# A change to a kernel

A Trainium2 kernel in raw Bass for eight cores. Each change is traced through the code before it is run; then its result is given, and at the end why.

## The inputs

From the reference program:

~~~python
kernel_name = 'mk_sandwich_d1_jaxref_1024_826f98'
def setup_inputs(seed: int = 0):
    np.random.seed(seed)
    _w = jnp.asarray
    def _L0_attn_setup():
        import math
        import jax, jax.numpy as jnp
        import numpy as np
        N_HEAD = 16
        STEP_DIM = 4
        def _make_mask(T):
            m = jnp.tril(jnp.ones((T, T), dtype=jnp.float32))
            cols = jnp.arange(T)
            keep_col = cols % STEP_DIM != STEP_DIM - 1
            return m * keep_col[None, :].astype(jnp.float32)
        key = jax.random.key(seed)
        ks = jax.random.split(key, 9)
        B, T, C = (2, 2048, 1024)
        s = 1.0 / math.sqrt(C)
        return {'x': jax.random.normal(ks[0], (B, T, C), dtype=jnp.float32), 'Wq': jax.random.normal(ks[1], (C, C), dtype=jnp.float32) * s, 'bq': jnp.zeros((C,), dtype=jnp.float32), 'Wk': jax.random.normal(ks[2], (C, C), dtype=jnp.float32) * s, 'bk': jnp.zeros((C,), dtype=jnp.float32), 'Wv': jax.random.normal(ks[3], (C, C), dtype=jnp.float32) * s, 'bv': jnp.zeros((C,), dtype=jnp.float32), 'Wp': jax.random.normal(ks[4], (C, C), dtype=jnp.float32) * s, 'bp': jnp.zeros((C,), dtype=jnp.float32)}
    _L0_attn_in = _L0_attn_setup()
    def _L0_ffn_setup():
        import jax, jax.numpy as jnp
        import numpy as np
        NUM_OPS, B, T, D = (8, 8, 512, 1024)
        key = jax.random.key(seed)
        k1, k2, k3, k4 = jax.random.split(key, 4)
        x = jax.random.normal(k1, (B, T, D), dtype=jnp.float32)
        W = jax.random.normal(k2, (NUM_OPS, D, D), dtype=jnp.float32) * 0.02
        b = jnp.zeros((NUM_OPS, D), dtype=jnp.float32)
        logits = 0.001 * jax.random.normal(k3, (NUM_OPS,), dtype=jnp.float32)
        u = jax.random.uniform(k4, (NUM_OPS,), dtype=jnp.float32, minval=1e-06, maxval=1.0 - 1e-06)
        return {'x': x, 'W': W, 'b': b, 'logits': logits, 'u': u}
    _L0_ffn_in = _L0_ffn_setup()
    _d = {
        "L0_attn_x": _L0_attn_in["x"],
        "L0_attn_Wq": _L0_attn_in["Wq"],
        "L0_attn_bq": _L0_attn_in["bq"],
        "L0_attn_Wk": _L0_attn_in["Wk"],
        "L0_attn_bk": _L0_attn_in["bk"],
        "L0_attn_Wv": _L0_attn_in["Wv"],
        "L0_attn_bv": _L0_attn_in["bv"],
        "L0_attn_Wp": _L0_attn_in["Wp"],
        "L0_attn_bp": _L0_attn_in["bp"],
        "L0_ffn_W": _L0_ffn_in["W"],
        "L0_ffn_b": _L0_ffn_in["b"],
        "L0_ffn_logits": _L0_ffn_in["logits"],
        "L0_ffn_u": _L0_ffn_in["u"],
    }
    _x0 = _d["L0_attn_x"]
    _d["L0_attn_x"] = jax.random.normal(jax.random.fold_in(jax.random.key(seed), 1), (4, 4096, 1024), dtype=_x0.dtype)
    del _x0
    return _d
~~~

## The kernel

This version passes the check below. Parts that the changes do not touch are left out, as marked.

~~~python
import numpy as np
import ml_dtypes
import concourse.bass as bass
import concourse.mybir as mybir
from concourse.bass_utils import run_bass_kernel_spmd
from concourse.bass_core_rust import IndirectOffsetOnAxis
F32 = mybir.dt.float32
BF16 = mybir.dt.bfloat16
I32 = mybir.dt.int32
AF = mybir.ActivationFunctionType
ALU = mybir.AluOpType
AX = mybir.AxisListType
B, T, C, H, D = 4, 4096, 1024, 16, 64
KT = 3072
TQ = 2048
NT = 4
EPS = 1e-5
SBUF_LOW = 2176
SBUF_HIGH = 229368
LOG8 = float(np.log(8.0))
BAND = 86
N0 = [0, 84, 170, 256, 340, 426]
DIAG = [[0], [1], [2, 5], [3, 4]]
def host_masks(r):
    m = np.zeros((128, 6, BAND), dtype=np.float32)
    for j in range(6):
        key = 128 * j + np.arange(128)
        pos = 4 * (key // 3) + key % 3
        query = 2 * (N0[j] + np.arange(BAND)) + r
        m[:, j, :] = pos[:, None] <= query[None, :]
    return np.ascontiguousarray(m.reshape(128, 6 * BAND))
def steps_of(t):
    full = [[(c, 0, 512, 0)] for c in range(6 * t)]
    diag = []
    for js in DIAG:
        off, parts = 0, []
        for j in js:
            parts.append((6 * t + j, N0[j], 512 - N0[j], off))
            off += 512 - N0[j]
        diag.append(parts)
    return full + diag
STEPS = []
FIRST, LAST = [], []
# ... lines 44 to 48 left out
NP = len(STEPS) // 2
BASE = [FIRST[8 * t] for t in range(NT)]
COUNT = [LAST[8 * t + 7] + 1 - FIRST[8 * t] for t in range(NT)]
TAIL = [12, 13, 14, 15]
def masked(s):
    k, parts = STEPS[s]
    return parts[0][0] >= 6 * (k // 8)
def unit_us(u):
    return {"K": 1.32, "Q": 1.73, "V": 1.73, "N": 0.4, "C": 0.2, "O": 1.73, "F": 1.73}[u[0]]
def proj_units(n):
    q = [("Q", n, e) for e in range(8)]
    k0, k1 = [[("K", g, e) for e in range(8)] for g in (2 * n, 2 * n + 1)]
    v0, v1 = [[("V", g, sc, eh) for sc in range(3) for eh in range(2)] for g in (2 * n, 2 * n + 1)]
    k0 = k0[:3] + [("N", "Q", n, 0)] + k0[3:6] + [("N", "Q", n, 1)] + k0[6:]
    v0 = v0[:3] + [("N", "K", 2 * n, 0)] + v0[3:5] + [("N", "K", 2 * n, 1)] + v0[5:]
    v1 = v1[:2] + [("N", "K", 2 * n + 1, 0)] + v1[2:4] + [("N", "K", 2 * n + 1, 1)] + v1[4:] + [("C", n)]
    return q + k0 + v0 + k1 + v1
def lead_units():
    t = [("T", i) for i in range(10)]
    k0, k1 = [[("K", g, e) for e in range(8)] for g in (0, 1)]
    q = [("Q", 0, e) for e in range(8)]
    v0, v1 = [[("V", g, sc, eh) for sc in range(3) for eh in range(2)] for g in (0, 1)]
    nk, nq = [("N", "K", g, h) for g in range(2) for h in range(2)], [("N", "Q", 0, h) for h in range(2)]
    out = t[:3] + k0[:4] + t[3:4] + k0[4:6] + t[4:5] + k0[6:] + t[5:6] + k1[:3] + nk[:1] + k1[3:] + nk[1:2]
    out += v0[:2] + t[6:7] + nk[2:3] + v0[2:4] + t[7:8] + nk[3:] + v0[4:] + t[8:9] + v1[:2] + t[9:]
    out += q + v1[2:3] + nq[:1] + v1[3:4] + nq[1:] + v1[4:5] + [("C", 0)] + v1[5:]
    return out
def post_units():
    o = [[("O", s, eh) for eh in range(2)] for s in range(16)]
    f = [[("F", s, eh) for eh in range(2)] for s in range(16)]
    mid = o[0] + o[1]
    for s in range(2, 12):
        mid += o[s] + f[s - 2]
    mid += f[10] + f[11]
    return mid
# ... lines 84 to 96 left out
def whole(u):
    return (u, 0, 8 if u[0] in "KQVOF" else 1)
def step_us(s):
    return sum(w for _, _, w, _ in STEPS[s][1]) / 512
# ... lines 101 to 113 left out
def token_tiles():
    def kv(g):
        return [("kv", 384 * g + 128 * i, g % 2, 128 * i) for i in range(3)]
    def qt(n):
        return [("q", 512 * n + 128 * i, 2, 128 * i) for i in range(4)]
    out = kv(0) + kv(1) + qt(0)
    for n in range(1, 4):
        out += qt(n) + kv(2 * n) + kv(2 * n + 1)
    return out
TILES = token_tiles()
Q_TILE = [6, 10, 20, 30]
KV_TILE = [0, 3, 14, 17, 24, 27, 34, 37]
# ... lines 126 to 170 left out
        elif u[0] in "KQ":
# ... lines 172 to 242 left out
        by, late = (sp, 1.35) if k < 31 else (act, 1.0)
# ... lines 244 to 274 left out
PE_Q, DVE_Q, ACT_Q, POOL_Q, SP_Q = make_order()
def numbers(queue, *kinds):
    out = {}
    for _, kind, key in queue:
        if kind in kinds:
            out[key] = len(out) + 1
    return out
UNITS = [part[0] for _, kind, part in PE_Q if kind == "unit" and part[1] == 0]
UNIT_N = {u: i + 1 for i, u in enumerate(UNITS)}
LEAD = len(lead_units()) - 10
def bank_number(u):
    return (UNIT_N[u] - 1) % (4 if UNIT_N[u] <= LEAD else 2)
def banks_before():
    last, out = {}, {}
    for u in UNITS:
        if bank_number(u) in last:
            out[u] = last[bank_number(u)]
        last[bank_number(u)] = u
    return out
BEFORE = banks_before()
EVD_N = numbers(DVE_Q, "evict")
EVA_N = numbers(ACT_Q, "evict")
SQ_N = numbers(DVE_Q, "square")
SQUARES = list(SQ_N)
NORM_N = numbers(DVE_Q, "norm")
MASK_N = numbers(POOL_Q, "mask")
ZADD_N = numbers(DVE_Q, "zadd")
FADD_N = numbers(DVE_Q, "fadd")
BROWS = 16
def build_nc():
    nc = bass.Bass("TRN2", target_bir_lowering=False, dynamic_dma_scratch_size=2048)
    xq_d = nc.dram_tensor("xq", [TQ, C], F32, kind="ExternalInput").ap()
    xkv_d = nc.dram_tensor("xkv", [KT, C], F32, kind="ExternalInput").ap()
    wq_d = nc.dram_tensor("wq", [C, C], F32, kind="ExternalInput").ap()
    wk_d = nc.dram_tensor("wk", [C, C], F32, kind="ExternalInput").ap()
    wv_d = nc.dram_tensor("wv", [C, C], F32, kind="ExternalInput").ap()
    wp_d = nc.dram_tensor("wp", [C, C], F32, kind="ExternalInput").ap()
    bq_d = nc.dram_tensor("bq", [128, 8], F32, kind="ExternalInput").ap()
    bk_d = nc.dram_tensor("bk", [128, 8], F32, kind="ExternalInput").ap()
    bv_d = nc.dram_tensor("bv", [1, C], F32, kind="ExternalInput").ap()
    bp_d = nc.dram_tensor("bp", [1, C], F32, kind="ExternalInput").ap()
    wf_d = nc.dram_tensor("wf", [8 * C, C], F32, kind="ExternalInput").ap()
    bf_d = nc.dram_tensor("bf", [8, C], F32, kind="ExternalInput").ap()
    lu_d = nc.dram_tensor("lu", [1, 16], F32, kind="ExternalInput").ap()
    mk_d = nc.dram_tensor("mk", [128, 6 * BAND], F32, kind="ExternalInput").ap()
    out_d = nc.dram_tensor("out", [TQ, C], F32, kind="ExternalOutput").ap()
    zscr_d = nc.dram_tensor("zscr", [32, C], F32, kind="Internal").ap()
# ... lines 322 to 330 left out
    cf[:, 0:8] = 8 - np.arange(8)[None, :]
    cf[:, 8:16] = 128 * np.arange(8)[None, :] + part[:, None]
    for j in range(8):
        cf[:, 16 + j] = part // 32 == j % 4
# ... lines 335 to 337 left out
    def sb(name, shape, dt):
        size = int(np.prod(shape[1:])) * (2 if dt == BF16 else 4)
        place[name] = top[0]
        top[0] += (size + 31) // 32 * 32
        assert top[0] <= SBUF_HIGH
        return nc.alloc_sbuf_tensor_at(name, shape, dt, offset=place[name])
    def over(name, shape, dt, home, skip=0):
        return nc.alloc_sbuf_tensor_at(name, shape, dt, offset=place[home] + skip)
    Ksb = sb("Ksb", [128, 8, 8, 384], BF16)
    Vsb = sb("Vsb", [128, 24, C], BF16)
    QY = sb("QY", [128, NT, 8, 512], BF16)
    wkb = sb("wkb", [128, 8, C], BF16)
    wqb = sb("wqb", [128, 8, C], BF16)
    wvb = sb("wvb", [128, 8, C], BF16)
    Pr = sb("Pr", [128, 4, 2, 512], BF16)
    fmA = sb("fmA", [128, 8, 384], BF16)
# ... lines 354 to 381 left out
    gsc = sb("gsc", [128, 28], F32)
    gcol = sb("gcol", [128, 8], I32)
    gidx = sb("gidx", [128, 1], I32)
    xs_in = [over(f"xin{i}", [128, C], F32, "Vsb", 18 * 2048 + 4096 * i) for i in range(3)]
    fmQ = over("fmQ", [128, 8, 512], BF16, "Ksb", 6 * 6144)
    xs_lead = xs_in + [over(f"xq{i}", [128, C], F32, "QY", 8192 + 4096 * i) for i in range(6)] + [over("xz", [128, C], F32, "zb")]
    tok = [over(f"tok{i}", [128, C], BF16, "Ksb", 6 * 6144 + 8192 + 2048 * i) for i in range(2)]
    wpb = over("wpb", [128, 8, C], BF16, "wqb")
    wfb = over("wfb", [128, 8, C], BF16, "wkb")
    bpb = over("bpb", [128, C], F32, "wvb")
    bfb = over("bfb", [128, C], F32, "wvb", 4096)
    zf = over("zf", [128, C], F32, "wvb", 8192)
    ff = over("ff", [128, C], F32, "wvb", 12288)
    xr = [over(f"xr{i}", [128, C], F32, "fmA", 4096 * i) for i in range(3)] + [over("xr3", [128, C], F32, "ksq")]
    ln3 = over("ln3", [128, C], BF16, "bvb")
    ln3T = [over("ln3Ta", [128, 8, 128], BF16, "bvb", 2048), ln3Tb]
    brow = [over(f"brow{i}", [128, C], BF16, "QY", 2048 * i) for i in range(2)]
    bsel = over("bsel", [128, 128], BF16, "QY", 4096)
    tst = over("tst", [128, 4, 64], F32, "QY", 4608)
    brest = [over(f"brest{i}", [128, C], F32, "QY", 8192 + 4096 * i) for i in range(2)]
    tfo = [yev, zev, zb]
    ln3t = [ln3, over("ln3t", [128, C], BF16, "wvb", 8192)]
    fm = [fmA, fmB, fmQ]
    sps = [nc.alloc_psum_tensor(f"sps{i}", [128, 2, 512], F32) for i in range(2)]
    yzs = nc.alloc_psum_tensor("yz", [128, 2, 512], F32)
    yps, zps = yzs[:, 0, :], yzs[:, 1, :]
    pjs = nc.alloc_psum_tensor("pj", [128, 2, 512], F32)
    pj = [pjs[:, i, :] for i in range(2)]
    tail_ps = [pjs[:], sps[0][:], sps[1][:], yzs[:]]
    lead_banks = pj + [yps, zps]
    def bank(u):
        return lead_banks[bank_number(u)]
    def sem(name):
        return nc.alloc_semaphore(name=name)
    s_lead = [sem(f"s_lead{i}") for i in range(10)]
    s_tok = [sem(f"s_tok{i}") for i in range(3)]
    s_turnin = sem("s_turnin")
    s_feat = sem("s_feat")
    s_cbf = sem("s_cbf")
    s_const = sem("s_const")
    s_lu = sem("s_lu")
    s_bv = sem("s_bv")
    s_w = {(n, h): sem(f"s_{n}{h}") for n in ("wk", "wq", "wv", "wp") for h in range(2)}
# ... lines 425 to 465 left out
    s_zroot = sem("s_zroot")
    s_x1 = sem("s_x1")
    s_xbn = sem("s_xbn")
    s_xstat = sem("s_xstat")
    s_xlog = sem("s_xlog")
    s_xroot = sem("s_xroot")
    s_ln3 = sem("s_ln3")
    s_turn = [sem(f"s_turn{i}") for i in range(2)]
    s_fadd = sem("s_fadd")
    s_fbn = sem("s_fbn")
# ... lines 476 to 478 left out
    s_fin = sem("s_fin")
    s_done = sem("s_done")
    s_brow = sem("s_brow")
    s_ot = sem("s_ot")
    s_ft = sem("s_ft")
    s_tzbn = sem("s_tzbn")
    s_tzst = sem("s_tzst")
    s_tzlog = sem("s_tzlog")
    s_tzroot = sem("s_tzroot")
    s_tx = sem("s_tx")
    s_txbn = sem("s_txbn")
    s_txst = sem("s_txst")
    s_txlog = sem("s_txlog")
    s_txroot = sem("s_txroot")
    s_tln = sem("s_tln")
    s_tfbn = sem("s_tfbn")
    s_tfst = sem("s_tfst")
    s_tflog = sem("s_tflog")
    s_tfroot = sem("s_tfroot")
    s_tfin = sem("s_tfin")
    s_tscale = sem("s_tscale")
    s_tsum = sem("s_tsum")
    s_tdone = sem("s_tdone")
    s_out = [sem(f"s_out{i}") for i in range(4)]
    def evicted(u):
        if u[0] in "KQV":
            return (s_eva, EVA_N[u]) if u in EVA_N else (s_evd, EVD_N[u])
        if u[0] == "N":
            return s_norm, NORM_N[u]
        if u[0] == "C":
            return s_cmax, u[1] + 1
        return (s_zadd, ZADD_N[u[1:]]) if u[0] == "O" else (s_fadd, FADD_N[u[1:]])
    def fm_view(i):
        _, _, slot, col = TILES[i]
        return fm[slot][:, :, col:col + 128]
    def x_of(i):
        return xs_lead[i] if i < 10 else xs_in[i % 3]
    def turn_bank(i):
        return sps[i % 2][:, (i // 2) % 2, :].bitcast(BF16).rearrange("p (c f) -> p c f", c=8)
    def tensor_engine():
        PE = nc.tensor
        def wait_tiles(first, count):
            if first < 10:
                PE.wait_ge(s_feat, first + count)
            else:
                for i in (first + count - 2, first + count - 1):
                    PE.wait_ge(s_fm[i % 2], 16 * (i // 2 - 4))
        def turnin(i):
            PE.wait_ge(s_apply, i + 1)
            if i >= 4:
                PE.wait_ge(s_feat, i - 3)
            for c in range(8):
                mm = PE.transpose(turn_bank(i)[:, c, :], tok[i % 2][:, 128 * c:128 * c + 128], cbf[:, 160:288])
            mm.then_inc(s_turnin, 1)
        def unit(part):
            u, c0, c1 = part
            n = UNIT_N[u]
            ps = bank(u)
            if u in BEFORE and c0 == 0:
                free_sem, free_n = evicted(BEFORE[u])
                PE.wait_ge(free_sem, free_n)
            if u[0] == "K":
# ... lines 541 to 543 left out
                for c in range(c0, c1):
                    if (g, e) == (0, 0) and c % 4 == 0:
                        PE.wait_ge(s_w["wk", c // 4], 16)
                    mm = PE.matmul(ps[:, 0:384], wkb[:, c, 128 * e:128 * e + 128], fm[g % 2][:, c, :],
                                   start=(c == 0), stop=(c == 7))
            elif u[0] == "Q":
# ... lines 550 to 552 left out
                for c in range(c0, c1):
                    if t == 0 and e == 0 and c % 4 == 0:
                        PE.wait_ge(s_w["wq", c // 4], 16)
                    mm = PE.matmul(ps[:], wqb[:, c, 128 * e:128 * e + 128], fmQ[:, c, :],
                                   start=(c == 0), stop=(c == 7))
            elif u[0] == "V":
                _, g, sc, eh = u
                for c in range(c0, c1):
                    if (g, sc, eh) == (0, 0, 0) and c % 4 == 0:
                        PE.wait_ge(s_w["wv", c // 4], 16)
                    mm = PE.matmul(ps[:], fm[g % 2][:, c, 128 * sc:128 * sc + 128],
                                   wvb[:, c, 512 * eh:512 * eh + 512], start=(c == 0), stop=(c == 7))
            elif u[0] == "N":
                w = 384 if u[1] == "K" else 512
                PE.wait_ge(s_sq, SQ_N[u])
                for j in range(4):
                    mm = PE.matmul(ps[32 * j:32 * j + 32, 0:w], cbf[:, 0:32], ksq[:, w * j:w * j + w],
                                   start=True, stop=True, tile_position=(0, 32 * j))
            elif u[0] == "C":
                PE.wait_ge(s_bnd, 4 * (u[1] + 1))
# ... lines 573 to 583 left out
            else:
                _, s, eh = u
                if eh == 0 and c0 == 0:
                    PE.wait_ge(s_turn[s % 2], 16 * (s // 2 + 1))
                for c in range(c0, c1):
                    if s == 0 and eh == 0:
# ... lines 590 to 592 left out
            if c1 == whole(u)[2]:
                mm.then_inc(s_unit, 1)
        def qk(m):
            for s in (2 * m, 2 * m + 1):
# ... lines 597 to 602 left out
                for c, n0, w, off in parts:
# ... lines 604 to 606 left out
                    mm = PE.matmul(sps[s % 2][:, 1, off:off + w], Ksb[64:128, g, hp, kc:kc + 128],
                                   QY[64:128, t, hp, n0:n0 + w], start=True, stop=True, tile_position=(64, 0))
                mm.then_inc(s_qk, 1)
        def qk_ready(t):
            for u in (("K", 2 * t, 7), ("K", 2 * t + 1, 7), ("Q", t, 7)):
                ev_sem, ev_n = evicted(u)
                PE.wait_ge(ev_sem, ev_n)
# ... lines 614 to 640 left out
        def rowsum(m):
# ... lines 642 to 645 left out
            if first and k < 8:
                for hd in range(2):
                    PE.matmul(zps[64 + 32 * hd:96 + 32 * hd, :], cbf[:, 320:352], Pr[:, 2 * m % 4, hd, :],
                              start=True, stop=False, tile_position=(0, 64 + 32 * hd))
            for i in range(len(STEPS[2 * m][1])):
                for a in range(2):
                    _, n0, w, off = STEPS[2 * m + a][1][i]
                    for hd in range(2):
                        j = 32 * (2 * a + hd)
                        mm = PE.matmul(zps[j:j + 32, n0:n0 + w], cbf[:, 288:320], Pr[:, (2 * m + a) % 4, hd, off:off + w],
                                       start=first and not (a == 1 and k < 8), stop=final and off > 0, tile_position=(0, j))
            mm.then_inc(s_pv, 1)
        def tail_begin(s, eh):
            bank = tail_ps[s - 12][:, eh, :]
            PE.matmul(bank, bsel[:], brow[0][:, 512 * eh:512 * eh + 512], start=True, stop=False)
            for c in range(7):
                PE.matmul(bank, QY[:, 3, c, 128 * (s - 12):128 * (s - 11)],
                          wpb[:, c, 512 * eh:512 * eh + 512], start=False, stop=False)
        def tail_end(s, eh):
            PE.matmul(tail_ps[s - 12][:, eh, :], QY[:, 3, 7, 128 * (s - 12):128 * (s - 11)],
                      wpb[:, 7, 512 * eh:512 * eh + 512], start=False, stop=True).then_inc(s_ot, 1)
        def tail_o(s):
            if s == 12:
# ... lines 669 to 671 left out
                    ev_sem, ev_n = evicted(u)
                    PE.wait_ge(ev_sem, ev_n)
            if s == 13:
                PE.wait_ge(s_exp, 2 * NP - 1)
            if s == 14:
                PE.wait_ge(s_exp, 2 * NP)
            if s == 15:
                PE.wait_ge(s_ycopy, 32)
                PE.wait_ge(s_zcopy, 32)
            tail_begin(s, 0)
            if s < 15:
                tail_begin(s, 1)
            else:
                PE.wait_ge(s_ynorm, 32)
                for r in (12, 13, 14):
                    tail_end(r, 0)
                    tail_end(r, 1)
                tail_end(15, 0)
                tail_begin(15, 1)
                tail_end(15, 1)
        def tail_f(s):
            PE.wait_ge(s_turn[s % 2], 16 * (s // 2 + 1))
            for eh in range(2):
                bank = tail_ps[s - 12][:, eh, :]
                PE.matmul(bank, bsel[:], brow[1][:, 512 * eh:512 * eh + 512], start=True, stop=False)
                for c in range(8):
                    mm = PE.matmul(bank, ln3T[s % 2][:, c, :], wfb[:, c, 512 * eh:512 * eh + 512],
                                   start=False, stop=(c == 7))
                mm.then_inc(s_ft, 1)
        PE.wait_ge(s_cbf, 16)
        for _, kind, key in PE_Q:
            if kind == "unit":
                unit(key)
            elif kind == "turnin":
                turnin(key)
            elif kind == "qk":
                qk(key)
            elif kind == "pv":
                pv(key)
                rowsum(key)
            elif kind == "tailo":
                tail_o(key)
            else:
                tail_f(key)
    def vector_engine():
        V = nc.vector
        def stats(i):
            x, st = x_of(i), lnst[:, i % 2, :]
            if i < 10:
                V.wait_ge(s_lead[i], 16)
            else:
                V.wait_ge(s_tok[i % 3], 16 * ((i - 10) // 3 + 1))
            V.bn_stats(out=st[:, 0:6], in_=x[:, 0:512]).then_inc(s_bn, 1)
            V.bn_stats(out=st[:, 6:12], in_=x[:, 512:1024]).then_inc(s_bn, 1)
            V.wait_ge(s_bn, 2 * i + 2)
            V.bn_aggr(out=st[:, 12:14], in_=st[:, 0:12]).then_inc(s_stat, 1)
        def apply(i):
            st = lnst[:, i % 2, :]
            V.wait_ge(s_rstd, i + 1)
            if i >= 12:
                V.wait_ge(s_fm[i % 2], 16 * (i // 2 - 5))
            elif i >= 2:
                V.wait_ge(s_turnin, i - 1)
            V.tensor_scalar(out=tok[i % 2][:], in0=x_of(i)[:], scalar1=st[:, 12:13], scalar2=st[:, 15:16],
                            op0=ALU.subtract, op1=ALU.mult).then_inc(s_apply, 1)
        def evict(u):
            ps = bank(u)
            V.wait_ge(s_unit, UNIT_N[u])
            if u[0] == "V":
# ... lines 741 to 745 left out
            elif u[0] == "K":
                _, g, e = u
                V.tensor_scalar(out=Ksb[:, g, e, :], in0=ps[:, 0:384], scalar1=bkc[:, e:e + 1], scalar2=None,
                                op0=ALU.add).then_inc(s_evd, 1)
            else:
                _, t, e = u
                V.tensor_scalar(out=QY[:, t, e, :], in0=ps[:], scalar1=bqc[:, e:e + 1], scalar2=None,
                                op0=ALU.add).then_inc(s_evd, 1)
        def square(u):
            _, what, n, half = u
            ev_sem, ev_n = evicted((what, n, 4 * half + 3))
            V.wait_ge(ev_sem, ev_n)
            if SQ_N[u] > 1:
                V.wait_ge(s_unit, UNIT_N[SQUARES[SQ_N[u] - 2]])
            if what == "K":
                src = Ksb[:, n, 4 * half:4 * half + 4, :].rearrange("p e f -> p (e f)")
                V.tensor_tensor(out=ksq[:, 0:1536], in0=src, in1=src, op=ALU.mult).then_inc(s_sq, 1)
            else:
                src = QY[:, n, 4 * half:4 * half + 4, :].rearrange("p e f -> p (e f)")
                V.tensor_tensor(out=ksq[:], in0=src, in1=src, op=ALU.mult).then_inc(s_sq, 1)
        def norm(u):
            _, what, n, half = u
            ps = bank(u)
            V.wait_ge(s_unit, UNIT_N[u])
            if what == "K":
                V.reduce_max(out=nkm[:, half, n:n + 1], in_=ps[:, 0:384], axis=AX.X).then_inc(s_norm, 1)
            else:
                V.reduce_max(out=nqm[:, half:half + 1], in_=ps[:], axis=AX.X).then_inc(s_norm, 1)
        def bound(n):
            V.wait_ge(s_norm, max(NORM_N["N", "K", 2 * n + 1, 1], NORM_N["N", "Q", n, 1]))
            V.reduce_max(out=dgt[:, 0:2], in_=nkm[:, :, 0:2 * n + 2], axis=AX.X).then_inc(s_bnd, 1)
            V.wait_ge(s_bnd, 4 * n + 1)
            V.tensor_tensor(out=dgt[:, 2:4], in0=dgt[:, 0:2], in1=nqm[:], op=ALU.mult).then_inc(s_bnd, 1)
            V.wait_ge(s_bnd, 4 * n + 2)
            for h in range(2):
                V.tensor_scalar(out=prodm[:, 4 * h:4 * h + 4], in0=cfs[:, 16 + 4 * h:20 + 4 * h],
                                scalar1=dgt[:, 2 + h:3 + h], scalar2=None, op0=ALU.mult).then_inc(s_bnd, 1)
        def cmax(n):
            V.wait_ge(s_unit, UNIT_N["C", n])
            V.tensor_scalar(out=cc[:], in0=bank(("C", n))[:, 0:8], scalar1=1e-12, scalar2=None,
                            op0=ALU.max).then_inc(s_cmax, 1)
        def negate(n):
            V.wait_ge(s_croot, n + 1)
            V.tensor_scalar(out=negc[:, 8 * n:8 * n + 8], in0=cc[:], scalar1=0.5, scalar2=-1.0,
                            op0=ALU.add, op1=ALU.mult).then_inc(s_negc, 1)
        def select():
            V.wait_ge(s_gum, 2)
# ... lines 793 to 798 left out
            V.wait_ge(s_sel, 3)
            V.tensor_tensor(out=gsc[:, 0:8], in0=gsc[:, 9:17], in1=cfs[:, 0:8], op=ALU.mult).then_inc(s_sel, 1)
            V.wait_ge(s_sel, 4)
            V.reduce_max(out=gsc[:, 17:18], in_=gsc[:, 0:8], axis=AX.X).then_inc(s_sel, 1)
            V.wait_ge(s_sel, 5)
            V.tensor_scalar(out=gsc[:, 18:19], in0=gsc[:, 17:18], scalar1=-1024.0, scalar2=8192.0,
                            op0=ALU.mult, op1=ALU.add).then_inc(s_sel, 1)
            V.tensor_scalar(out=gidx[:], in0=gsc[:, 17:18], scalar1=-1.0, scalar2=8.0,
                            op0=ALU.mult, op1=ALU.add).then_inc(s_sel, 1)
            V.wait_ge(s_sel, 6)
            V.tensor_scalar(out=gcol[:], in0=cfs[:, 8:16], scalar1=gsc[:, 18:19], scalar2=None,
                            op0=ALU.add).then_inc(s_sel, 1)
        def ycopy(k):
            V.wait_ge(s_pv, LAST[k] + 1)
            if k >= 2:
                V.wait_ge(s_ynorm, k - 1)
            V.tensor_copy(out=yev[:, k % 2, :], in_=yps[:]).then_inc(s_ycopy, 1)
            V.tensor_copy(out=zev[:, k % 2, :], in_=zps[:]).then_inc(s_zcopy, 1)
        def zinv(k):
            V.wait_ge(s_zrow[k % 2], 32 * (k // 2 + 1))
            V.tensor_tensor(out=zi[:, k % 2, 0, :], in0=zr[:, k % 2, 0, :], in1=zr[:, k % 2, 1, :],
                            op=ALU.add).then_inc(s_zsum, 1)
            V.wait_ge(s_zsum, k + 1)
            V.reciprocal(out=zi[:, k % 2, 1, :], in_=zi[:, k % 2, 0, :]).then_inc(s_zinv, 1)
        def ynorm(k):
            t, hp = k // 8, k % 8
            V.wait_ge(s_zback[k % 2], 32 * (k // 2 + 1))
            V.tensor_tensor(out=QY[:, t, hp, :], in0=yev[:, k % 2, :], in1=zb[:, k % 2, :],
                            op=ALU.mult).then_inc(s_ynorm, 1)
        def zadd(key):
            s, eh = key
            u = ("O", s, eh)
            if u == ("O", 0, 0):
                V.wait_ge(s_bp, 16)
            V.wait_ge(s_unit, UNIT_N[u])
            if s > 0:
                V.wait_ge(s_x1, 2 * s - 1)
                V.wait_ge(s_zbn, 2 * s - 1 + eh)
            V.tensor_tensor(out=zf[:, 512 * eh:512 * eh + 512], in0=bank(u),
                            in1=bpb[:, 512 * eh:512 * eh + 512], op=ALU.add).then_inc(s_zadd, 1)
        def zstat(s):
            st = zst[:, s % 2, :]
            for eh in range(2):
                V.wait_ge(s_zadd, ZADD_N[s, eh])
                V.bn_stats(out=st[:, 6 * eh:6 * eh + 6], in_=zf[:, 512 * eh:512 * eh + 512]).then_inc(s_zbn, 1)
            V.wait_ge(s_zbn, 2 * s + 2)
            V.bn_aggr(out=st[:, 12:14], in_=st[:, 0:12]).then_inc(s_zstat, 1)
        def x1(s):
            st, xt = zst[:, s % 2, :], xst[:, s % 2, :]
            V.wait_ge(s_zroot, s + 1)
            V.wait_ge(s_res[s % 4], 16 * (s // 4 + 1))
            V.scalar_tensor_tensor(out=xr[s % 4][:], in0=zf[:], scalar=st[:, 15:16], in1=xr[s % 4][:],
                                   op0=ALU.mult, op1=ALU.add).then_inc(s_x1, 1)
            V.tensor_tensor(out=sml[:, s % 4, 0:1], in0=st[:, 12:13], in1=st[:, 15:16], op=ALU.mult).then_inc(s_x1, 1)
            V.wait_ge(s_x1, 2 * s + 1)
            for eh in range(2):
                V.bn_stats(out=xt[:, 6 * eh:6 * eh + 6], in_=xr[s % 4][:, 512 * eh:512 * eh + 512]).then_inc(s_xbn, 1)
            V.wait_ge(s_xbn, 2 * s + 2)
            V.bn_aggr(out=xt[:, 12:14], in_=xt[:, 0:12]).then_inc(s_xstat, 1)
        def layer3(s):
            xt = xst[:, s % 2, :]
            V.wait_ge(s_xroot, s + 1)
            if s > 0:
                V.wait_ge(s_turn[(s - 1) % 2], 16 * ((s - 1) // 2 + 1))
            V.tensor_scalar(out=ln3[:], in0=xr[s % 4][:], scalar1=xt[:, 12:13], scalar2=xt[:, 15:16],
                            op0=ALU.subtract, op1=ALU.mult).then_inc(s_ln3, 1)
        def fadd(key):
            s, eh = key
            u = ("F", s, eh)
            if u == ("F", 0, 0):
                V.wait_ge(s_bf, 16)
            V.wait_ge(s_unit, UNIT_N[u])
            if s > 0:
                V.wait_ge(s_fin, 2 * s - 1)
            V.tensor_tensor(out=ff[:, 512 * eh:512 * eh + 512], in0=bank(u),
                            in1=bfb[:, 512 * eh:512 * eh + 512], op=ALU.add).then_inc(s_fadd, 1)
        def fstat(s):
            st = fst[:, s % 2, :]
            for eh in range(2):
                V.wait_ge(s_fadd, FADD_N[s, eh])
                V.bn_stats(out=st[:, 6 * eh:6 * eh + 6], in_=ff[:, 512 * eh:512 * eh + 512]).then_inc(s_fbn, 1)
            V.wait_ge(s_fbn, 2 * s + 2)
            V.bn_aggr(out=st[:, 12:14], in_=st[:, 0:12]).then_inc(s_fstat, 1)
        def final(s):
            st, x = fst[:, s % 2, :], xr[s % 4]
            V.wait_ge(s_froot, s + 1)
            V.scalar_tensor_tensor(out=x[:], in0=ff[:], scalar=st[:, 15:16], in1=x[:],
                                   op0=ALU.mult, op1=ALU.add).then_inc(s_fin, 1)
            V.scalar_tensor_tensor(out=sml[:, s % 4, 1:2], in0=st[:, 12:13], scalar=st[:, 15:16],
                                   in1=sml[:, s % 4, 0:1], op0=ALU.mult, op1=ALU.add).then_inc(s_fin, 1)
            V.wait_ge(s_fin, 2 * s + 2)
            V.tensor_scalar(out=x[:], in0=x[:], scalar1=sml[:, s % 4, 1:2], scalar2=None,
                            op0=ALU.subtract).then_inc(s_done, 1)
        def tail_z(s):
            j = s - 12
            for eh in range(2):
                V.wait_ge(s_ot, 2 * j + eh + 1)
                V.bn_stats(out=tst[:, j, 6 * eh:6 * eh + 6], in_=tail_ps[j][:, eh, :]).then_inc(s_tzbn, 1)
            V.wait_ge(s_tzbn, 2 * j + 2)
            V.bn_aggr(out=tst[:, j, 12:14], in_=tst[:, j, 0:12]).then_inc(s_tzst, 1)
        def tail_x(s):
            j = s - 12
            x, st = xr[s % 4][:].rearrange("p (a f) -> p a f", a=2), tst[:, j, :]
            V.wait_ge(s_tzroot, j + 1)
            V.wait_ge(s_res[s % 4], 16 * (s // 4 + 1))
            V.scalar_tensor_tensor(out=x, in0=tail_ps[j], scalar=st[:, 15:16], in1=x,
                                   op0=ALU.mult, op1=ALU.add).then_inc(s_tx, 1)
            V.tensor_tensor(out=st[:, 48:49], in0=st[:, 12:13], in1=st[:, 15:16], op=ALU.mult).then_inc(s_tx, 1)
            V.wait_ge(s_tx, 2 * j + 1)
            for eh in range(2):
                V.bn_stats(out=st[:, 16 + 6 * eh:22 + 6 * eh], in_=x[:, eh, :]).then_inc(s_txbn, 1)
            V.wait_ge(s_txbn, 2 * j + 2)
            V.bn_aggr(out=st[:, 28:30], in_=st[:, 16:28]).then_inc(s_txst, 1)
            V.wait_ge(s_txst, 2 * j + 1)
            V.tensor_scalar(out=st[:, 49:50], in0=st[:, 28:29], scalar1=-1.0, scalar2=None,
                            op0=ALU.mult).then_inc(s_txst, 1)
        def tail_fs(s):
            j = s - 12
            for eh in range(2):
                V.wait_ge(s_ft, 2 * j + eh + 1)
                V.bn_stats(out=tst[:, j, 32 + 6 * eh:38 + 6 * eh], in_=tail_ps[j][:, eh, :]).then_inc(s_tfbn, 1)
            V.wait_ge(s_tfbn, 2 * j + 2)
            V.bn_aggr(out=tst[:, j, 44:46], in_=tst[:, j, 32:44]).then_inc(s_tfst, 1)
        def tail_last(s):
            j, x = s - 12, xr[s % 4]
            V.wait_ge(s_tfroot, 3 * j + 1)
            for eh in range(2):
                half = x[:, 512 * eh:512 * eh + 512]
                V.scalar_tensor_tensor(out=half, in0=tail_ps[j][:, eh, :], scalar=tst[:, j, 47:48], in1=half,
                                       op0=ALU.mult, op1=ALU.add).then_inc(s_tfin, 1)
        for _, kind, key in DVE_Q:
            if kind == "fixed":
                V.memset(cst[:, 0:1], EPS).then_inc(s_fixed, 1)
                V.memset(cst[:, 1:2], -LOG8).then_inc(s_fixed, 1)
            elif kind == "select":
                V.wait_ge(s_const, 48)
                select()
# ... lines 936 to 961 left out
            elif kind == "x1":
                x1(key)
            elif kind == "ln3":
                layer3(key)
            elif kind == "fadd":
# ... lines 967 to 979 left out
    def scalar_engine():
        A = nc.scalar
        def rstd(i):
            st = lnst[:, i % 2, :]
            A.wait_ge(s_stat, i + 1)
            A.activation(out=st[:, 14:15], in_=st[:, 13:14], func=AF.Ln, bias=cst[:, 0:1],
                         scale=1.0).then_inc(s_logv, 1)
            A.wait_ge(s_logv, i + 1)
            A.activation(out=st[:, 15:16], in_=st[:, 14:15], func=AF.Exp, scale=-0.5).then_inc(s_rstd, 1)
        def feature(i):
            A.wait_ge(s_turnin, i + 1)
            A.activation(out=fm_view(i), in_=turn_bank(i), func=AF.Copy).then_inc(s_feat, 1)
        def zroot(s):
            st = zst[:, s % 2, :]
            A.wait_ge(s_zstat, s + 1)
            A.activation(out=st[:, 14:15], in_=st[:, 13:14], func=AF.Ln, bias=cst[:, 0:1],
                         scale=1.0).then_inc(s_zlog, 1)
            A.wait_ge(s_zlog, s + 1)
            A.activation(out=st[:, 15:16], in_=st[:, 14:15], func=AF.Exp, scale=-0.5).then_inc(s_zroot, 1)
        def x1root(s):
            st = xst[:, s % 2, :]
            A.wait_ge(s_xstat, s + 1)
            A.activation(out=st[:, 14:15], in_=st[:, 13:14], func=AF.Ln, bias=cst[:, 0:1],
                         scale=1.0).then_inc(s_xlog, 1)
            A.wait_ge(s_xlog, s + 1)
            A.activation(out=st[:, 15:16], in_=st[:, 14:15], func=AF.Exp, scale=-0.5).then_inc(s_xroot, 1)
        def froot(s):
            st = fst[:, s % 2, :]
            A.wait_ge(s_fstat, s + 1)
            A.activation(out=st[:, 14:15], in_=st[:, 13:14], func=AF.Ln, bias=cst[:, 0:1],
                         scale=1.0).then_inc(s_flog, 1)
            A.wait_ge(s_flog, s + 1)
            A.activation(out=st[:, 15:16], in_=st[:, 14:15], func=AF.Exp, scale=-0.5).then_inc(s_froot, 1)
        def evict(u):
            ps = bank(u)
            if u == ("K", 0, 0):
                A.wait_ge(s_const, 48)
            A.wait_ge(s_unit, UNIT_N[u])
            if u[0] == "K":
                _, g, e = u
                A.activation(out=Ksb[:, g, e, :], in_=ps[:, 0:384], func=AF.Identity,
                             bias=bkc[:, e:e + 1], scale=1.0).then_inc(s_eva, 1)
            else:
                _, t, e = u
                A.activation(out=QY[:, t, e, :], in_=ps[:], func=AF.Identity,
                             bias=bqc[:, e:e + 1], scale=1.0).then_inc(s_eva, 1)
        def croot(n):
            A.wait_ge(s_cmax, n + 1)
            A.activation(out=cc[:], in_=cc[:], func=AF.Ln).then_inc(s_clog, 1)
            A.wait_ge(s_clog, n + 1)
            A.activation(out=cc[:], in_=cc[:], func=AF.Exp, scale=0.5, bias=cst[:, 1:2]).then_inc(s_croot, 1)
        def exp(s):
            k, parts = STEPS[s]
            wide = sum(w for _, _, w, _ in parts)
            if s == 2 * FIRST[k] and k % 8 == 0:
                A.wait_ge(s_negc, k // 8 + 1)
            A.wait_ge(s_qk, s + 1)
            if s >= 4:
                A.wait_ge(s_pv, s // 2 - 1)
            A.activation(out=Pr[:, s % 4, :, 0:wide], in_=sps[s % 2][:, :, 0:wide], func=AF.Exp,
                         bias=negc[:, k:k + 1], scale=0.125).then_inc(s_exp, 1)
        def tail_zroot(s):
            st = tst[:, s - 12, :]
            A.wait_ge(s_tzst, s - 11)
            A.activation(out=st[:, 14:15], in_=st[:, 13:14], func=AF.Ln, bias=cst[:, 0:1],
                         scale=1.0).then_inc(s_tzlog, 1)
            A.wait_ge(s_tzlog, s - 11)
            A.activation(out=st[:, 15:16], in_=st[:, 14:15], func=AF.Exp, scale=-0.5).then_inc(s_tzroot, 1)
        def tail_ln(s):
            j, st = s - 12, tst[:, s - 12, :]
            A.wait_ge(s_txst, 2 * j + 2)
            A.activation(out=st[:, 30:31], in_=st[:, 29:30], func=AF.Ln, bias=cst[:, 0:1],
                         scale=1.0).then_inc(s_txlog, 1)
            A.wait_ge(s_txlog, j + 1)
            A.activation(out=st[:, 31:32], in_=st[:, 30:31], func=AF.Exp, scale=-0.5).then_inc(s_txroot, 1)
            A.wait_ge(s_txroot, 2 * j + 1)
            A.activation(out=st[:, 50:51], in_=st[:, 49:50], func=AF.Identity,
                         scale=st[:, 31:32]).then_inc(s_txroot, 1)
            if s == 13:
                A.wait_ge(s_x1, 23)
            else:
                A.wait_ge(s_turn[(s - 2) % 2 if s > 12 else 1], 16 * (6 if s == 12 else (s - 2) // 2 + 1))
            A.wait_ge(s_txroot, 2 * j + 2)
            A.activation(out=ln3t[s % 2][:], in_=xr[s % 4][:], func=AF.Identity, bias=st[:, 50:51],
                         scale=st[:, 31:32]).then_inc(s_tln, 1)
        def tail_froot(s):
            j, st = s - 12, tst[:, s - 12, :]
            A.wait_ge(s_tfst, j + 1)
            A.activation(out=st[:, 46:47], in_=st[:, 45:46], func=AF.Ln, bias=cst[:, 0:1],
                         scale=1.0).then_inc(s_tflog, 1)
            A.wait_ge(s_tflog, j + 1)
            A.activation(out=st[:, 47:48], in_=st[:, 46:47], func=AF.Exp, scale=-0.5).then_inc(s_tfroot, 1)
            A.wait_ge(s_tfroot, 3 * j + 1)
            A.activation(out=st[:, 51:52], in_=st[:, 44:45], func=AF.Identity, bias=st[:, 48:49],
                         scale=st[:, 47:48]).then_inc(s_tfroot, 1)
            A.wait_ge(s_tfroot, 3 * j + 2)
            A.activation(out=st[:, 52:53], in_=st[:, 51:52], func=AF.Identity, scale=-1.0).then_inc(s_tfroot, 1)
        def tail_scale(s):
            j = s - 12
            A.wait_ge(s_tfroot, 3 * j + 3)
            for eh in range(2):
                A.activation(out=tfo[j][:, eh, :], in_=tail_ps[j][:, eh, :], func=AF.Identity,
                             bias=tst[:, j, 52:53], scale=tst[:, j, 47:48]).then_inc(s_tscale, 1)
        def tail_out(s):
            j, x = s - 12, xr[s % 4]
            A.wait_ge(s_tfroot, 3 * j + 3)
            for eh in range(2):
                half = x[:, 512 * eh:512 * eh + 512]
                A.wait_ge(s_tfin, eh + 1)
                A.activation(out=half, in_=half, func=AF.Identity, bias=tst[:, j, 52:53],
                             scale=1.0).then_inc(s_tdone, 1)
        for _, kind, key in ACT_Q:
            if kind == "warm":
                A.wait_ge(s_fixed, 2)
                A.activation(out=gt[:, 0:1], in_=cst[:, 0:1], func=AF.Ln).then_inc(s_warm, 1)
            elif kind == "feature":
                feature(key)
            elif kind == "gumbel":
                A.wait_ge(s_lu, 16)
                A.wait_ge(s_warm, 1)
                A.activation(out=gt[:, 0:8], in_=lub[:, 8:16], func=AF.Ln).then_inc(s_gum, 1)
                A.wait_ge(s_gum, 1)
                A.activation(out=gt[:, 8:16], in_=gt[:, 0:8], func=AF.Ln, scale=-1.0).then_inc(s_gum, 1)
            elif kind == "rstd":
                rstd(key)
# ... lines 1105 to 1142 left out
    def pool_engine():
        G = nc.gpsimd
        def tail_sum(s):
            j, x = s - 12, xr[s % 4]
            for eh in range(2):
                half = x[:, 512 * eh:512 * eh + 512]
                G.wait_ge(s_tscale, 2 * j + eh + 1)
                G.tensor_tensor(out=half, in0=half, in1=tfo[j][:, eh, :], op=ALU.add).then_inc(s_tsum, 1)
        def mask(s):
            k, parts = STEPS[s]
            G.wait_ge(s_exp, s + 1)
            for i, (c, _, _, off) in enumerate(parts):
                j = c - 6 * (k // 8)
                view = Pr[:, s % 4, :, off:off + BAND]
                op = G.tensor_tensor(out=view, in0=view, in1=mk[:, j:j + 1, :].broadcast_to([128, 2, BAND]),
                                     op=ALU.mult)
            op.then_inc(s_mask, 1)
        def load_rows(name, dst, src, h):
            G.dma_start(out=dst[:, 4 * h:4 * h + 4, :],
                        in_=src[512 * h:512 * h + 512, :].rearrange("(c p) f -> p c f", p=128)
                        ).then_inc(s_w[name, h], 16)
# ... lines 1164 to 1183 left out
        def bias_select():
            G.wait_ge(s_brow, 12)
            G.memset(bsel[:], 0.0).then_inc(s_brow, 1)
            for i, p in enumerate((0, 32, 64)):
                G.wait_ge(s_brow, 13 + i)
                G.memset(bsel[p:p + 1, :], 1.0).then_inc(s_brow, 1)
            G.wait_ge(s_brow, BROWS)
        for _, kind, key in POOL_Q:
# ... lines 1192 to 1222 left out
            else:
                G.wait_ge(s_unit, UNIT_N["V", 7, 2, 1])
                G.indirect_dma_start(out=bfb[:], out_offset=None, in_=bf_d,
                                     in_offset=IndirectOffsetOnAxis(gidx[:, 0:1], 0)).then_inc(s_bf, 16)
    def sync_engine():
        S = nc.sync
        def token(i):
            what, row, _, _ = TILES[i]
            src = xkv_d if what == "kv" else xq_d
            if i < 10:
                if i == 3:
                    S.wait_ge(s_w["wk", 1], 16)
                if i == 6:
                    S.wait_ge(s_w["wv", 1], 16)
                S.dma_start(out=x_of(i)[:], in_=src[row:row + 128, :]).then_inc(s_lead[i], 16)
            else:
                if i == 10:
                    S.wait_ge(s_w["wq", 1], 16)
                S.wait_ge(s_apply, i - 2 if i >= 13 else i % 3 + 1)
                S.dma_start(out=x_of(i)[:], in_=src[row:row + 128, :]).then_inc(s_tok[i % 3], 16)
        def feature(i):
            what, row, slot, _ = TILES[i]
            S.wait_ge(s_apply, i + 1)
            if what == "q" and row >= 512:
                S.wait_ge(s_unit, UNIT_N["Q", row // 512 - 1, 7])
            if what == "kv" and row >= 768:
                S.wait_ge(s_unit, UNIT_N["V", row // 384 - 2, 2, 1])
            S.dma_start(out=fm_view(i), in_=tok[i % 2][:], transpose=True).then_inc(s_fm[i % 2], 16)
        for _, kind, key in SP_Q:
            if kind == "token":
# ... lines 1253 to 1274 left out
                S.wait_ge(s_zout, 16 * (key + 1))
                if key > 1:
                    S.wait_ge(s_ynorm, key - 1)
                for hd in range(2):
                    S.dma_start(out=zb[64 * hd:64 * hd + 64, key % 2, :],
                                in_=zscr_d[key, 512 * hd:512 * hd + 512].partition_broadcast(64)
                                ).then_inc(s_zback[key % 2], 16)
            elif kind == "biases":
                S.wait_ge(s_unit, UNIT_N["V", 7, 2, 1])
                S.dma_start(out=bpb[:], in_=bp_d[0].partition_broadcast(128)).then_inc(s_bp, 16)
            elif kind == "resid":
                if key == 0:
                    S.wait_ge(s_unit, UNIT_N["V", 7, 2, 1])
                if key >= 4:
                    S.wait_ge(s_out[key % 4], 16 * (key // 4))
                S.dma_start(out=xr[key % 4][:], in_=xq_d[128 * key:128 * key + 128, :]).then_inc(s_res[key % 4], 16)
            elif kind == "turn":
                if key < 12:
                    S.wait_ge(s_ln3, key + 1)
                else:
                    S.wait_ge(s_tln, key - 11)
                if key >= 14:
                    S.wait_ge(s_ft, 2 * (key - 13))
                elif key >= 2:
                    S.wait_ge(s_unit, UNIT_N["F", key - 2, 1])
                staged = ln3 if key < 12 else ln3t[key % 2]
                S.dma_start(out=ln3T[key % 2][:], in_=staged[:], transpose=True).then_inc(s_turn[key % 2], 16)
            elif kind == "tailstore":
                for eh in range(2):
                    if key < 15:
                        S.wait_ge(s_tsum, 2 * (key - 12) + eh + 1)
                    else:
                        S.wait_ge(s_tdone, eh + 1)
                    S.dma_start(out=out_d[128 * key:128 * key + 128, 512 * eh:512 * eh + 512],
                                in_=xr[key % 4][:, 512 * eh:512 * eh + 512]).then_inc(s_out[key % 4], 16)
            else:
                S.wait_ge(s_done, key + 1)
                S.dma_start(out=out_d[128 * key:128 * key + 128, :], in_=xr[key % 4][:]).then_inc(s_out[key % 4], 16)
        for i in range(4):
            S.wait_ge(s_out[i], 80)
    tensor_engine()
    vector_engine()
    scalar_engine()
    pool_engine()
    sync_engine()
    return nc
_NC_CACHE = {}
def _get_nc():
    if "nc" not in _NC_CACHE:
        _NC_CACHE["nc"] = build_nc()
    return _NC_CACHE["nc"]
# ... lines 1326 to 1366 left out
~~~

## The check

Each version is built for the chip and then run in the instruction-level simulator with its race detector on. The run must end, and the outputs must be finite and agree with the reference within bounds. A version can fail by a data race, a semaphore race, a deadlock, NaN or inf, wrong values, a read of memory that it has not written, or a refusal by the build. The simulator fills memory that was never written with NaN and refuses most reads of bytes that still belong to an earlier tile.

## Change 1, to the kernel above

~~~diff
--- before.py
+++ after.py
@@ -400,7 +400,8 @@
     tst = over("tst", [128, 4, 64], F32, "QY", 4608)
     brest = [over(f"brest{i}", [128, C], F32, "QY", 8192 + 4096 * i) for i in range(2)]
     tfo = [yev, zev, zb]
-    ln3t = [ln3, over("ln3t", [128, C], BF16, "wvb", 8192)]
+    ln3t = [over(f"ln3t{i}", [128, C], BF16, "QY", 8192 + 2048 * i) for i in range(4)]
+    ln3Tt = [over(f"ln3Tt{i}", [128, 8, 128], BF16, "QY", 16384 + 2048 * i) for i in range(4)]
     fm = [fmA, fmB, fmQ]
     sps = [nc.alloc_psum_tensor(f"sps{i}", [128, 2, 512], F32) for i in range(2)]
     yzs = nc.alloc_psum_tensor("yz", [128, 2, 512], F32)
@@ -695,7 +696,7 @@
                 bank = tail_ps[s - 12][:, eh, :]
                 PE.matmul(bank, bsel[:], brow[1][:, 512 * eh:512 * eh + 512], start=True, stop=False)
                 for c in range(8):
-                    mm = PE.matmul(bank, ln3T[s % 2][:, c, :], wfb[:, c, 512 * eh:512 * eh + 512],
+                    mm = PE.matmul(bank, ln3Tt[s - 12][:, c, :], wfb[:, c, 512 * eh:512 * eh + 512],
                                    start=False, stop=(c == 7))
                 mm.then_inc(s_ft, 1)
         PE.wait_ge(s_cbf, 16)
@@ -903,15 +904,11 @@
             V.wait_ge(s_res[s % 4], 16 * (s // 4 + 1))
             V.scalar_tensor_tensor(out=x, in0=tail_ps[j], scalar=st[:, 15:16], in1=x,
                                    op0=ALU.mult, op1=ALU.add).then_inc(s_tx, 1)
-            V.tensor_tensor(out=st[:, 48:49], in0=st[:, 12:13], in1=st[:, 15:16], op=ALU.mult).then_inc(s_tx, 1)
-            V.wait_ge(s_tx, 2 * j + 1)
+            V.wait_ge(s_tx, j + 1)
             for eh in range(2):
                 V.bn_stats(out=st[:, 16 + 6 * eh:22 + 6 * eh], in_=x[:, eh, :]).then_inc(s_txbn, 1)
             V.wait_ge(s_txbn, 2 * j + 2)
             V.bn_aggr(out=st[:, 28:30], in_=st[:, 16:28]).then_inc(s_txst, 1)
-            V.wait_ge(s_txst, 2 * j + 1)
-            V.tensor_scalar(out=st[:, 49:50], in0=st[:, 28:29], scalar1=-1.0, scalar2=None,
-                            op0=ALU.mult).then_inc(s_txst, 1)
         def tail_fs(s):
             j = s - 12
             for eh in range(2):
@@ -1043,24 +1040,25 @@
             A.wait_ge(s_tzst, s - 11)
             A.activation(out=st[:, 14:15], in_=st[:, 13:14], func=AF.Ln, bias=cst[:, 0:1],
                          scale=1.0).then_inc(s_tzlog, 1)
-            A.wait_ge(s_tzlog, s - 11)
+            A.wait_ge(s_tzlog, 2 * (s - 12) + 1)
             A.activation(out=st[:, 15:16], in_=st[:, 14:15], func=AF.Exp, scale=-0.5).then_inc(s_tzroot, 1)
+            A.wait_ge(s_tzroot, s - 11)
+            A.activation(out=st[:, 48:49], in_=st[:, 12:13], func=AF.Identity,
+                         scale=st[:, 15:16]).then_inc(s_tzlog, 1)
         def tail_ln(s):
             j, st = s - 12, tst[:, s - 12, :]
-            A.wait_ge(s_txst, 2 * j + 2)
+            A.wait_ge(s_txst, j + 1)
             A.activation(out=st[:, 30:31], in_=st[:, 29:30], func=AF.Ln, bias=cst[:, 0:1],
                          scale=1.0).then_inc(s_txlog, 1)
             A.wait_ge(s_txlog, j + 1)
             A.activation(out=st[:, 31:32], in_=st[:, 30:31], func=AF.Exp, scale=-0.5).then_inc(s_txroot, 1)
-            A.wait_ge(s_txroot, 2 * j + 1)
-            A.activation(out=st[:, 50:51], in_=st[:, 49:50], func=AF.Identity,
+            A.wait_ge(s_txroot, 3 * j + 1)
+            A.activation(out=st[:, 49:50], in_=st[:, 28:29], func=AF.Identity,
                          scale=st[:, 31:32]).then_inc(s_txroot, 1)
-            if s == 13:
-                A.wait_ge(s_x1, 23)
-            else:
-                A.wait_ge(s_turn[(s - 2) % 2 if s > 12 else 1], 16 * (6 if s == 12 else (s - 2) // 2 + 1))
-            A.wait_ge(s_txroot, 2 * j + 2)
-            A.activation(out=ln3t[s % 2][:], in_=xr[s % 4][:], func=AF.Identity, bias=st[:, 50:51],
+            A.wait_ge(s_txroot, 3 * j + 2)
+            A.activation(out=st[:, 50:51], in_=st[:, 49:50], func=AF.Identity, scale=-1.0).then_inc(s_txroot, 1)
+            A.wait_ge(s_txroot, 3 * j + 3)
+            A.activation(out=ln3t[j][:], in_=xr[s % 4][:], func=AF.Identity, bias=st[:, 50:51],
                          scale=st[:, 31:32]).then_inc(s_tln, 1)
         def tail_froot(s):
             j, st = s - 12, tst[:, s - 12, :]
@@ -1070,6 +1068,7 @@
             A.wait_ge(s_tflog, j + 1)
             A.activation(out=st[:, 47:48], in_=st[:, 46:47], func=AF.Exp, scale=-0.5).then_inc(s_tfroot, 1)
             A.wait_ge(s_tfroot, 3 * j + 1)
+            A.wait_ge(s_tzlog, 2 * j + 2)
             A.activation(out=st[:, 51:52], in_=st[:, 44:45], func=AF.Identity, bias=st[:, 48:49],
                          scale=st[:, 47:48]).then_inc(s_tfroot, 1)
             A.wait_ge(s_tfroot, 3 * j + 2)
@@ -1293,12 +1292,10 @@
                     S.wait_ge(s_ln3, key + 1)
                 else:
                     S.wait_ge(s_tln, key - 11)
-                if key >= 14:
-                    S.wait_ge(s_ft, 2 * (key - 13))
-                elif key >= 2:
+                if 2 <= key < 12:
                     S.wait_ge(s_unit, UNIT_N["F", key - 2, 1])
-                staged = ln3 if key < 12 else ln3t[key % 2]
-                S.dma_start(out=ln3T[key % 2][:], in_=staged[:], transpose=True).then_inc(s_turn[key % 2], 16)
+                src, dst = (ln3, ln3T[key % 2]) if key < 12 else (ln3t[key - 12], ln3Tt[key - 12])
+                S.dma_start(out=dst[:], in_=src[:], transpose=True).then_inc(s_turn[key % 2], 16)
             elif kind == "tailstore":
                 for eh in range(2):
                     if key < 15:
~~~

### Trace

1. The diff in order.
 - Buffers: `ln3t` becomes four [128, C] BF16 tiles over "QY" at 8192 + 2048*i; new `ln3Tt` is four tiles over "QY" at 16384 + 2048*i.
 - `tail_f`: the stationary operand becomes `ln3Tt[s - 12]`.
 - `tail_x`: the write of st[:, 48:49] and the negation into st[:, 49:50] leave VectorE; s_tx and s_txst drop to one increment per tile.
 - `tail_zroot`: s_tzlog gets two increments per tile; ScalarE writes st 48.
 - `tail_ln`: s_txroot gets three increments per tile; waits on s_x1 and s_turn go.
 - `tail_froot`: a wait on s_tzlog is added.
 - SP "turn": waits on s_ft and, for keys 12 and 13, on s_unit go; source and destination are per tile.

2. Bytes. QY is [128, 4, 8, 512] BF16, 32768 bytes per partition and 8192 per t. ln3t0..3 fill 8192..16384, which is t = 1. ln3Tt0..3 fill 16384..24576, which is t = 2. `QY[:, 3, ...]`, read by `tail_begin` and `tail_end`, starts at 24576. brow takes 0..4096, bsel 4096..4352, tst 4608..5632. None of these meet the new tiles. The only named overlay that does is `brest`, at 8192..16384. No allocation grows.

3. Do the old contents of t = 1 and t = 2 have readers left? Their last matmul readers are the O units for s = 4..11. `tail_ln(12)` waits for s_txst 1, which follows `tail_x(12)`, which follows s_tzroot 1, then the `bn_stats` behind s_ot, incremented by `tail_end`. Matmuls complete in program order on TensorE, as the Trainium skill's TensorE page states. What remains is whether O up to 11 precede the tail on the PE queue; lines 669 to 671 are partly left out, but they end in waits on `evicted(u)` before the first tail matmul, consistent with that. For brest, `bias_select` waits s_brow 12 before writing bsel, and the tail matmuls read bsel and brow; the wait joining the two is in left-out lines, so nothing is claimed against it.

4. Counts of s_tx and s_txst. j = 0: the first `scalar_tensor_tensor` gives s_tx 1, wait j + 1 = 1. j = 3: wait 4, count 4. s_txst: one `bn_aggr` per tile, wait j + 1 in `tail_ln`. st[:, 29:30] is the variance from `bn_aggr` into 28:30, so the Ln reads a written value and st 49 is free for the scaled mean. These agree.

5. Counts of s_tzlog. j = 0: Ln gives 1, wait 1; Exp gives s_tzroot 1, wait s - 11 = 1; Identity writes 48 and gives 2. j = 1: Ln gives 3, wait 2*1 + 1 = 3, which only all three increments can meet. j = 3: wait 7. In `tail_froot` the wait is 2j + 2: 2, 4, 6, 8. Could a later tile's Ln meet the wait for 2 early? If zroot(13) came first on this queue, it already waited for 3, so the value 2 was complete. For j = 3 the value 8 needs every increment. st 48 is thus ordered before its read as bias.

6. Counts of s_txroot. Tile j: Exp to 3j + 1, the scaled mean to 3j + 2, the negation to 3j + 3, each waited for before its result is read. j = 3: 10, 11, 12. All operands are [128, 1] SBUF columns at fp32, legal for ScalarE as scale and bias. Negated mean times rstd is what st 50 held before.

7. Do the removed buffer waits protect anything still shared? The s_x1 23 wait guarded the old ln3t over zf at wvb 8192, no longer used. The s_turn wait guarded reuse of the staging tiles, now one per tile. The s_ft wait in "turn" guarded reuse of ln3T[0] and ln3T[1], now ln3Tt per tile. As memory, all four turns are disjoint, and all are issued from SP, one transpose stream.

8. Is the semaphore still separate per tile? No: the DMA still ends in `.then_inc(s_turn[key % 2], 16)`. Turns 0, 2, ..., 10 bring s_turn[0] to 96. Turn 12 brings it to 112, turn 14 to 128. `tail_f(12)` waits `16 * (s // 2 + 1)` = 112, and `tail_f(14)` waits 128. On s_turn[1], turn 13 goes to 112 and turn 15 to 128.

9. What kept turn 14 from being in flight with turn 12 before? Two lines: SP's s_ft wait of 2*(14 - 13) = 2, reached after `tail_f(12)` passed its wait for 112, and `tail_ln(14)`'s wait on s_turn[0] of 16*7 = 112. Both are gone. Turn 14 now waits only for s_tln 3. That follows `tail_ln(14)`, whose waits are s_txst 3, s_txlog 3 and its own s_txroot chain; behind them stand `tail_x(14)`, s_tzroot 3 and s_ot. None of these waits on turn 12 having landed. SP issuing turn 12 first does not help: the skill's DMA page says completion is not FIFO per issuing engine, and that two DMAs in flight on one semaphore can fill each other's count.

10. Followed through: turn 12 is in flight with, say, 8 of its increments landed, so s_turn[0] = 104. Turn 14 is issued and 8 of its engines finish early, so the value is 112. `tail_f(12)` passes and reads ln3Tt[0] only partly written. The wait for 112 can be met by different increments. Turns 13 and 15 repeat this on s_turn[1].

11. Could queue order close it? Only if `tail_fs(12)` stands before `tail_x(14)` on VectorE, or `tail_froot(12)` before `tail_ln(14)` on ScalarE, since those wait behind `tail_f(12)`. That order is in make_order, left out. No printed wait supplies it. None of the data that `tail_x(14)` needs comes from `tail_f(12)`, so the reverse order is the more natural one.

12. Turns 10 and 12, and 11 and 13. `layer3(11)` waits s_turn[0] 96, and F(11, 0) on PE waits s_turn[1] 96. With the F units ahead of the tail, as step 3 reads the eviction waits, turns 10 and 11 have landed before s_ot moves. This pair looks closed, subject to the left-out lines.

13. Weighing. The arithmetic on ScalarE, the new counts and the new QY homes hold up. The open place is s_turn, which still alternates over two semaphores while both lines separating its users by two keys were removed. That is expected to be met first, as a semaphore race at `tail_f(12)`'s wait for 112, with the partly written ln3Tt[0] as its consequence. The doubt is the unseen queue order, which alone could restore the ordering.

Verdict before the run: it fails with a semaphore race (chance of passing: 29 in 100).

### Result

The version failed with a semaphore race.

~~~text
SemaphoreRace: SP (I-11437) increments semaphore 188:s_turn0 from 112 to 128 and is not ordered after PE (I-6999)'s wait for it >= 112, which can be met by SP (I-11433) (incremented it to 112) and also by this update: on hardware the wait may pass after either.
~~~

## Trying a fix

Steps 8 to 10 found this fault. `s_turn0` is `s_turn[0]`: SP I-11433 is turn 12 (to 112), I-11437 is turn 14 (to 128), and PE I-6999 is `tail_f(12)`'s wait. Each tail turn needs its own semaphore, which also mends turns 13 and 15.

~~~diff
--- before.py
+++ after.py
@@ -473,4 +473,5 @@
     s_ln3 = sem("s_ln3")
     s_turn = [sem(f"s_turn{i}") for i in range(2)]
+    s_tturn = [sem(f"s_tturn{i}") for i in range(4)]
     s_fadd = sem("s_fadd")
     s_fbn = sem("s_fbn")
@@ -692,5 +693,5 @@
                 tail_end(15, 1)
         def tail_f(s):
-            PE.wait_ge(s_turn[s % 2], 16 * (s // 2 + 1))
+            PE.wait_ge(s_tturn[s - 12], 16)
             for eh in range(2):
                 bank = tail_ps[s - 12][:, eh, :]
@@ -1296,5 +1297,6 @@
                     S.wait_ge(s_unit, UNIT_N["F", key - 2, 1])
                 src, dst = (ln3, ln3T[key % 2]) if key < 12 else (ln3t[key - 12], ln3Tt[key - 12])
-                S.dma_start(out=dst[:], in_=src[:], transpose=True).then_inc(s_turn[key % 2], 16)
+                turned = s_turn[key % 2] if key < 12 else s_tturn[key - 12]
+                S.dma_start(out=dst[:], in_=src[:], transpose=True).then_inc(turned, 16)
             elif kind == "tailstore":
                 for eh in range(2):
~~~

Each tail semaphore receives one DMA's 16 increments and has one wait for 16, so no other turn can meet it. `s_turn` now ends at 96 on both entries, matching the largest printed waits in `layer3` and the F units. Four more semaphores should fit. The remaining risk is a second fault over the new QY tiles, such as an unseen reader of `brest`, or a left-out wait on `s_turn`. Chance of passing: 85 in 100.

The patched version passed the check.

The run confirms that the four tail turns no longer share a count and that four more semaphores fit; the patched version was not run on a chip. The patch cures the race and gives up nothing of the change: the turns may still be in flight together. The try's word "needs" is too strong: keeping SP's wait on `s_ft` would also have ordered turn 14 after `tail_f(12)`'s wait, at the price of that overlap. Turns 0 to 11 still alternate over `s_turn`, but there SP keeps its wait on the F unit two tiles back. The separate semaphores for turns 13 and 15 were not tested alone.

## Why change 1 failed

The rule is that an increment which a wait did not count is safe when it is ordered after that wait, or after the increments that the wait counted. The Trainium skill's DMA page gives the reason: two DMAs in flight on one semaphore can fill each other's count. Before the change, `S.wait_ge(s_ft, 2 * (key - 13))` and `tail_ln(14)`'s wait on `s_turn` supplied that order. A run of the failing version on a chip could go wrong: `tail_f(12)` could read `ln3Tt[0]` partly landed.

The trace in hindsight. The forecast before the first run was right, and steps 8 to 10 decided it. Three steps are false in a detail that does not touch the verdict. Step 2 calls `brest` the only named overlay that meets the new tiles, but `xq0` to `xq3`, placed over "QY" from 8192 to 24576, meet them too; they hold token tiles of the lead. Step 3 calls lines 669 to 671 partly left out, but all three are left out; the waits on `evicted(u)` are printed just after them. Step 11's "Only if" leaves out SP's own queue: a "tailstore" of tile 12 ahead of turn 14 would also have held it, since its wait on `s_tsum` stands behind `tail_f(12)`.

Steps 3, 11 and 12 leaned on left-out queue order and said so. The result settles step 11's doubt: no unseen order held turn 14 behind PE's wait. Step 10's `s_turn[1]` pair, 13 and 15, is likely the same fault but is not named in the message; the patched version separates it too.

To carry over. When a change gives each tile its own buffer and drops the waits that guarded reuse, check whether the DMAs still share a completion semaphore, and whether a removed wait was what ordered the later DMA's increments after the earlier wait, or after the increments which that wait counted. Either order is enough.
